# A change to a kernel

A Trainium2 kernel in Tile for eight cores. Each change is traced through the code before it is run; then its result is given, and at the end why.

## The inputs

From the reference program:

~~~python
kernel_name = 'mk_adj_preln_d2_adj_r2_d45499'
_drawn_inputs = setup_float32
def setup_float32(seed: int=0):
    np.random.seed(seed)
    _w = jnp.asarray
    def _rec_inputs():
        import jax
        import jax.numpy as jnp
        _gk = jax.random.key(0)
        x = -8.776e-05 + 1 * jax.random.normal(jax.random.fold_in(_gk, 1), (10000, 128), jnp.float32)
        _a = jax.random.bernoulli(jax.random.fold_in(_gk, 2), 0.0016, (10000, 10000))
        _a = jnp.logical_or(_a, jnp.eye(10000, dtype=bool))
        _af = _a.astype(jnp.float32)
        _af = _af * jax.random.uniform(jax.random.fold_in(_gk, 3), (10000, 10000), jnp.float32, 0.05, 1)
        adj = _af
        return (x, adj)
    x, adj = _rec_inputs()
    def _L0_gnn_setup():
        import jax, jax.numpy as jnp
        import numpy as np
        N_USER = 10000
        N_ITEM = 10000
        HID = 128
        key = jax.random.key(0)
        k1, k2, k3, k4, k5, k6, k7 = jax.random.split(key, 7)
        scale = 1.0 / np.sqrt(HID)
        return {'user_feat': jax.random.normal(k1, (N_USER, HID), dtype=jnp.float32), 'item_feat': jax.random.normal(k2, (N_ITEM, HID), dtype=jnp.float32), 'adj': jax.random.uniform(k3, (N_USER, N_ITEM), dtype=jnp.float32), 'W_item': jax.random.uniform(k4, (HID, HID), dtype=jnp.float32, minval=-scale, maxval=scale), 'b_item': jax.random.uniform(k5, (HID,), dtype=jnp.float32, minval=-scale, maxval=scale), 'W_user': jax.random.uniform(k6, (HID, HID), dtype=jnp.float32, minval=-scale, maxval=scale), 'b_user': jax.random.uniform(k7, (HID,), dtype=jnp.float32, minval=-scale, maxval=scale)}
    _L0_gnn_all = _L0_gnn_setup()
    _L0_gnn_in = {k: v for k, v in _L0_gnn_all.items() if k in ('item_feat', 'W_item', 'b_item', 'W_user', 'b_user')}
    del _L0_gnn_all
    def _L1_gnn_setup():
        import jax, jax.numpy as jnp
        import numpy as np
        key = jax.random.key(0)
        k1, k2, k3, k4 = jax.random.split(key, 4)
        N, F_in, F_out = (4096, 128, 128)
        x = jax.random.normal(k1, (N, F_in), dtype=jnp.float32)
        adj = jax.random.uniform(k2, (N, N), dtype=jnp.float32)
        lim = 1.0 / np.sqrt(F_in)
        W = jax.random.uniform(k3, (F_out, F_in), dtype=jnp.float32, minval=-lim, maxval=lim)
        b = jax.random.uniform(k4, (F_out,), dtype=jnp.float32, minval=-lim, maxval=lim)
        return {'x': x, 'adj': adj, 'W': W, 'b': b}
    _L1_gnn_all = _L1_gnn_setup()
    _L1_gnn_in = {k: v for k, v in _L1_gnn_all.items() if k in ('W', 'b')}
    del _L1_gnn_all
    return {'x': x, 'adj': adj, 'L0_gnn_item_feat': _L0_gnn_in['item_feat'], 'L0_gnn_W_item': _L0_gnn_in['W_item'], 'L0_gnn_b_item': _L0_gnn_in['b_item'], 'L0_gnn_W_user': _L0_gnn_in['W_user'], 'L0_gnn_b_user': _L0_gnn_in['b_user'], 'L1_gnn_W': _L1_gnn_in['W'], 'L1_gnn_b': _L1_gnn_in['b']}
def setup_float32(seed=0):
    import zlib
    import numpy as np
    out = dict(_drawn_inputs(seed))
    spreads = {}
    factors = {}
    for name, (base, spread) in spreads.items():
        noise = np.random.default_rng([zlib.crc32(name.encode()), seed]).standard_normal(out[name].shape)
        drawn = base * np.exp(spread * noise) if base else spread * noise
        out[name] = jnp.asarray(drawn.astype(out[name].dtype))
    for name, factor in factors.items():
        out[name] = (out[name] * factor).astype(out[name].dtype)
    return out
def setup_inputs():
    return {k: jnp.asarray(v).astype(jnp.bfloat16) for k, v in setup_float32(0).items()}
~~~

## The kernel

This version passes the check below.

~~~python
import contextlib
from concourse import mybir
from concourse.masks import make_identity
BF16 = mybir.dt.bfloat16
F32 = mybir.dt.float32
U32 = mybir.dt.uint32
ACT = mybir.ActivationFunctionType
ALU = mybir.AluOpType
F = 128
RP = 1250
G = 10
NROW = [128] * 9 + [98]
NK = [8] * 9 + [7]
EPS = 1e-5
GROUPS = [list(range(8))]
BANKS = [[0, 1, 2, 3], [4, 5, 6, 7], [8, 9]]
SHIPS = [[0, 1], [2, 3], [4, 5], [6, 7], [8], [9]]
CHUNKS = [(0, 1), (2, 3), (4,), (5, 6), (7, 8), (9,)]
N_BIG = 23
N_SMALL = 14
def input_shard_spec():
    rows = ("core_a", "core_b", "hbm")
    return {"x": (rows, None), "adj": (rows, None)}
def kernel(tc, ins, outs):
    nc = tc.nc
    x, adj, item = ins["x"], ins["adj"], ins["L0_gnn_item_feat"]
    ov = outs[0].rearrange("(r n) f -> r n f", r=8)
    mine = [nc.dram_tensor(f"mine{g}", [16, NK[g] * F], BF16) for g in range(G)]
    nout = [sum(NROW[g] for g in b) for b in SHIPS]
    mo = [nc.dram_tensor(f"mo{i}", [n, F], BF16) for i, n in enumerate(nout)]
    go = [nc.dram_tensor(f"go{i}", [8, n, F], BF16) for i, n in enumerate(nout)]
    with (
        tc.sbuf_pool(name="const", bufs=1) as cp,
        tc.sbuf_pool(name="adjb", bufs=N_BIG) as apb,
        tc.sbuf_pool(name="adjs", bufs=N_SMALL) as aps,
        tc.sbuf_pool(name="stage", bufs=3) as sp,
        tc.sbuf_pool(name="work", bufs=2) as wp,
        tc.psum_pool(name="acc0", bufs=2) as pa0,
        tc.psum_pool(name="acc1", bufs=1) as pa1,
        tc.psum_pool(name="psm", bufs=1) as psm,
    ):
        sup = cp.tile([128, 79, F], BF16, name="sup")
        itm = cp.tile([128, 79, F + 2], BF16, name="itm")
        with contextlib.ExitStack() as es:
            es.enter_context(tc.manual_schedule())
            def load(g, h):
                t = sp.tile([128, 2, 2500], BF16, name="stg")
                base = 128 * g + 64 * h
                n = min(64, RP - base)
                if n == 64:
                    av = adj[base:base + 64, :].rearrange("(b r) (q c) -> q r b c", b=2, q=4)
                    for q in range(4):
                        nc.sync.dma_start(out=t[32 * q:32 * q + 32, :, :], in_=av[q])
                else:
                    nc.gpsimd.memset(t[:, 1, :].bitcast(U32), 0)
                    av = adj[base:base + 32, :].rearrange("r (q c) -> q r c", q=4)
                    aw = adj[base + 32:base + n, :].rearrange("r (q c) -> q r c", q=4)
                    for q in range(4):
                        nc.sync.dma_start(out=t[32 * q:32 * q + n - 32, 1, :], in_=aw[q])
                    for q in range(4):
                        nc.sync.dma_start(out=t[32 * q:32 * q + 32, 0, :], in_=av[q])
                return t
            def new_tiles():
                return [(apb if len(c) > 1 else aps).tile([128, 4 * len(c), 128], U32,
                                                          name="adjB" if len(c) > 1 else "adjS") for c in CHUNKS]
            def flip(t, tiles, j, b):
                m = 32 * b
                c = CHUNKS[j]
                off = 64 * c[0]
                u = t[:, b % 2, :].bitcast(U32).rearrange("p (s u) -> p s u", s=2)
                if j < 5:
                    nc.vector.transpose(
                        tiles[j][:, :, m:m + 32],
                        u[:, :, off:off + 64 * len(c)].rearrange("p s (g c t) -> p g t s c", g=len(c), c=16, t=4))
                else:
                    nc.vector.transpose(
                        tiles[5][:, 0:3, m:m + 32],
                        u[:, :, off:off + 48].rearrange("p s (c t) -> p t s c", t=3))
                    nc.vector.transpose(
                        tiles[5][:, 3, :].bitcast(BF16)[:, m:m + 32],
                        t[:, b % 2, :].rearrange("p (s v) -> p s v", s=2)[:, :, 1234:1250])
            def lhs(tiles, k):
                if k == 78:
                    return tiles[5][:, 3, :].bitcast(BF16)[:, 0:128]
                c, i = k // 8, k % 8
                j = next(j for j, cc_ in enumerate(CHUNKS) if c in cc_)
                b = 4 * (c - CHUNKS[j][0]) + i // 2
                return tiles[j][:, b, :].bitcast(BF16).rearrange("p (m e) -> p m e", e=2)[:, :, i % 2]
            def slots(cols):
                return [k for c in cols for k in range(8 * c, 8 * c + NK[c])]
            adjT = {}
            st0 = [load(0, 0), load(0, 1)]
            iv = item.rearrange("(r o) f -> r o f", r=8)
            def load_item(g):
                k = 8 if g < 9 else 6
                nc.gpsimd.dma_start(
                    out=sup[:, 8 * g:8 * g + k, :],
                    in_=iv[:, 128 * g:128 * g + 16 * k, :].rearrange("r (c k) f -> r c (k f)", k=k))
            xt = cp.tile([128, G, F], BF16, name="xt")
            for g in range(4):
                load_item(g)
            ident = cp.tile([128, 128], BF16, name="ident")
            make_identity(nc, ident[:])
            nc.scalar.dma_start(out=xt[:, 0:9, :], in_=x[0:1152, :].rearrange("(g p) f -> p g f", p=128))
            nc.gpsimd.memset(xt[:, 9, :], 0.0)
            nc.scalar.dma_start(out=xt[0:98, 9, :], in_=x[1152:1250, :])
            for g in range(4, G):
                load_item(g)
            nc.gpsimd.dma_start(out=sup[:, 78, :], in_=iv[:, 1234:1250, :])
            wld = {}
            for wn in ("L0_gnn_W_item", "L0_gnn_W_user", "L1_gnn_W"):
                wld[wn] = cp.tile([128, 128], BF16, name=f"ld{wn}")
                nc.gpsimd.dma_start(out=wld[wn][:], in_=ins[wn][:, :])
            bias = {}
            for bn in ("L0_gnn_b_item", "L0_gnn_b_user", "L1_gnn_b"):
                t = cp.tile([128, F], BF16, name=f"B{bn}")
                nc.gpsimd.dma_start(out=t[:], in_=ins[bn].rearrange("(o f) -> o f", o=1)[:, :].to_broadcast([128, F]))
                bias[bn] = t
            ones = cp.tile([128, 128], BF16, name="ones")
            nc.gpsimd.memset(ones[:], 1.0 / 128)
            zero = cp.tile([128, 512], BF16, name="zero")
            nc.gpsimd.memset(zero[:], 0.0)
            epst = cp.tile([128, 1], F32, name="epst")
            nc.gpsimd.memset(epst[:], EPS)
            nc.gpsimd.dma_start(out=mine[9][:, :], in_=zero[0:112, 0:128])
            nc.vector.memset(itm[:, 0:78, F:F + 2], 1.0)
            tiles = new_tiles()
            adjT[0] = tiles
            def copy_item(g):
                k = 8 if g < 9 else 6
                nc.vector.tensor_copy(itm[:, 8 * g:8 * g + k, 0:F], sup[:, 8 * g:8 * g + k, :])
            def flips(bs, js):
                for b in bs:
                    for j in js:
                        flip(st0[b // 2], tiles, j, b)
            flips((0,), range(6))
            copy_item(0)
            flips((1,), range(6))
            copy_item(1)
            mv0 = cp.tile([128, G, 2], F32, name="mv0")
            for g in range(G):
                st = wp.tile([128, 6], F32, name="bst")
                nc.vector.bn_stats(st[:], xt[:, g, :])
                nc.vector.bn_aggr(mv0[:, g, :], st[:])
            rs0 = cp.tile([128, G], F32, name="rs0")
            nm0 = cp.tile([128, G], F32, name="nm0")
            nc.scalar.activation(rs0[:], mv0[:, :, 1], ACT.Sqrt, bias=epst[:])
            flips((2,), range(6))
            nc.vector.reciprocal(rs0[:], rs0[:])
            nc.vector.scalar_tensor_tensor(nm0[:], mv0[:, :, 0], -1.0, rs0[:], ALU.mult, ALU.mult)
            for j in range(6):
                flips((3,), (j,))
                if j < 3:
                    copy_item(2 + j)
            for g in range(5, G):
                copy_item(g)
            valid = cp.tile([128, 1], F32, name="valid")
            nc.vector.tensor_reduce(valid[:], ident[:].rearrange("p (a b) -> p a b", b=16)[:, :, 14:16],
                                    mybir.AxisListType.XY, ALU.add)
            nc.vector.tensor_scalar(itm[:, 78, 0:F], sup[:, 78, :], valid[:], None, ALU.mult)
            nc.vector.tensor_copy(itm[:, 78, F:F + 1], valid[:])
            def transposed(src, dst):
                pt = psm.tile([128, 128], BF16, name="ptr")
                nc.tensor.transpose(pt[:], src, ident[:])
                nc.scalar.copy(dst, pt[:])
            acc1 = [pa1.tile([128, len(b), F], F32, name=f"accb{i}") for i, b in enumerate(BANKS)]
            slot = {g: (acc1[i], j) for i, b in enumerate(BANKS) for j, g in enumerate(b)}
            for i, b in enumerate(BANKS):
                nc.tensor.matmul(acc1[i][:].rearrange("p j f -> p (j f)"), zero[:, 0:128], zero[:, 0:128 * len(b)],
                                 start=True, stop=True, skip_group_check=True)
            wT = {}
            for wn in wld:
                wT[wn] = cp.tile([128, 128], BF16, name=f"T{wn}")
                transposed(wld[wn][:], wT[wn][:])
            def layer0_mm(g, acc, cols):
                for k in slots(cols):
                    nc.tensor.matmul(acc[:], lhs(adjT[g], k), itm[:, k, 0:F + 1], start=(k == 0), stop=(k == 78))
            done = set()
            def layer1(r, c):
                bank, j = slot[r]
                done.add((r, c))
                for k in slots([c]):
                    nc.tensor.matmul(bank[:, j, :], lhs(adjT[r], k), sup[:, k, :],
                                     start=False, stop=(k == 78), skip_group_check=True)
            hTu = cp.tile([128, G, F], BF16, name="hTu")
            xs = cp.tile([128, G, F], F32, name="xs")
            dis = cp.tile([128, G], F32, name="dis")
            def pre(g):
                hr = wp.tile([128, F], BF16, name="hr")
                nc.scalar.activation(hr[:], xt[:, g, :], ACT.Relu, bias=nm0[:, g:g + 1], scale=rs0[:, g:g + 1])
                transposed(hr[:], hTu[:, g, :])
            def take(seq, n):
                for _ in range(min(n, len(seq))):
                    f, a = seq.pop(0)
                    f(*a)
            cc = es.enter_context(tc.collective(
                replica_groups=GROUPS, shared_outs=[sup[:]] + [t[:, :, :] for t in go], sems=G + len(SHIPS)))
            for g in range(G):
                fl = []
                acc = pa0.tile([128, F + 1], F32, name="acc")
                if g == 0:
                    layer0_mm(0, acc, (0, 1, 2, 3, 4))
                    pre(0)
                    layer0_mm(0, acc, (5, 6, 7, 8, 9))
                else:
                    layer0_mm(g, acc, range(G))
                if g + 1 < G:
                    s0, s1 = load(g + 1, 0), load(g + 1, 1)
                    adjT[g + 1] = nt = new_tiles()
                    fl = [(flip, (s0, nt, j, b)) for j in (0, 1, 3) for b in (0, 1)]
                    fl += [(flip, (s0, nt, j, b)) for j in (4, 2, 5) for b in (0, 1)]
                    fl += [(flip, (s1, nt, j, b)) for b in (2, 3) for j in range(6)]
                todo = [(layer1, (r, c)) for c in reversed(range(G)) for r in range(G)
                        if (r, c) not in done and max(r, c + 2) <= g]
                rsum = wp.tile([128, 1], F32, name="rsum")
                nc.scalar.copy(rsum[:], acc[:, F:F + 1])
                ag = wp.tile([128, F], BF16, name="ag")
                nc.scalar.copy(ag[:], acc[:, 0:F])
                dg = wp.tile([128, 128], BF16, name="dg")
                nc.gpsimd.tensor_scalar(dg[:], ident[:], rsum[:], None, ALU.mult)
                sq = wp.tile([128, 1], F32, name="sq")
                isz = wp.tile([128, 1], F32, name="isz")
                nc.gpsimd.tensor_scalar(isz[:], rsum[:], -1.0, None, ALU.is_equal)
                nc.gpsimd.tensor_scalar(sq[:], rsum[:], isz[:], 1.0, ALU.add, ALU.add)
                take(todo, 1)
                agT = wp.tile([128, 128], BF16, name="agT")
                transposed(ag[:], agT[:])
                rt = wp.tile([128, 2], F32, name="rt")
                nc.scalar.activation(rt[:, 0:1], sq[:], ACT.Sqrt)
                take(todo, 1)
                py = psm.tile([128, F], F32, name="py")
                nc.tensor.matmul(py[:], hTu[:, g, :], wT["L0_gnn_W_user"][:], start=True, stop=False)
                nc.tensor.matmul(py[:], ones[:], bias["L0_gnn_b_user"][:], start=False, stop=False)
                nc.tensor.matmul(py[:], dg[:], bias["L0_gnn_b_item"][:], start=False, stop=False)
                nc.tensor.matmul(py[:], agT[:], wT["L0_gnn_W_item"][:], start=False, stop=True)
                take(fl, 9 if g < 4 else 6)
                x1 = xs[:, g, :]
                nc.vector.scalar_tensor_tensor(x1, py[:], 0.0, xt[:, g, :], ALU.max, ALU.add)
                st = wp.tile([128, 6], F32, name="bst")
                nc.vector.bn_stats(st[:], x1)
                mv = wp.tile([128, 2], F32, name="bmv")
                nc.vector.bn_aggr(mv[:], st[:])
                nc.scalar.activation(rt[:, 1:2], mv[:, 1:2], ACT.Sqrt, bias=epst[:])
                take(fl, 0)
                ri = wp.tile([128, 2], F32, name="ri")
                nc.vector.reciprocal(ri[:], rt[:])
                nm = wp.tile([128, 1], F32, name="nm")
                nc.vector.scalar_tensor_tensor(nm[:], mv[:, 0:1], -1.0, ri[:, 1:2], ALU.mult, ALU.mult)
                nc.vector.scalar_tensor_tensor(dis[:, g:g + 1], isz[:], 0.0, ri[:, 0:1], ALU.is_equal, ALU.mult)
                hr = wp.tile([128, F], BF16, name="hr")
                nc.scalar.activation(hr[:], x1, ACT.Relu, bias=nm[:], scale=ri[:, 1:2])
                take(todo, 4)
                hT = wp.tile([128, 128], BF16, name="hT")
                transposed(hr[:], hT[:])
                take(todo, 1)
                ps = psm.tile([128, F], F32, name="ps")
                nc.tensor.matmul(ps[:], ones[:], bias["L1_gnn_b"][:], start=True, stop=False)
                nc.tensor.matmul(ps[:], hT[:], wT["L1_gnn_W"][:], start=False, stop=True)
                sd = wp.tile([128, F], BF16, name="sd")
                nc.scalar.activation(sd[:], ps[:], ACT.Copy, scale=dis[:, g:g + 1])
                if g < 9:
                    nc.scalar.dma_start(out=mine[g][:, :].rearrange("c (k f) -> (c k) f", k=8), in_=sd[:])
                else:
                    nc.scalar.dma_start(out=mine[g][:, 0:6 * F].rearrange("c (k f) -> c k f", k=6), in_=sd[0:96, :])
                    nc.scalar.dma_start(out=mine[g][14:16, 6 * F:7 * F], in_=sd[96:98, :])
                if g + 1 < G:
                    pre(g + 1)
                dst = sup[:, 8 * g:8 * g + NK[g], :].rearrange("p k f -> p (k f)")
                inc = cc.remote_dma_broadcast_einops(dst, mine[g][:, :], remote_sem=cc.sems[g],
                                                     repeat="R c f -> S (R c) f")
                cc.wait_inc(cc.sems[g], inc, acquire=[dst])
                take(fl, 6)
                nc.vector.scalar_tensor_tensor(xs[:, g, :], sd[:], dis[:, g:g + 1], x1, ALU.mult, ALU.add)
                take(fl, 99)
                take(todo, 99)
            for i, b in enumerate(SHIPS):
                fo = wp.tile([128, 2, F], BF16, name="fo")
                for j, r in enumerate(b):
                    for c in range(G):
                        if (r, c) not in done:
                            layer1(r, c)
                    bank, jj = slot[r]
                    nc.vector.scalar_tensor_tensor(fo[:, j, :], bank[:, jj, :], dis[:, r:r + 1], xs[:, r, :],
                                                   ALU.mult, ALU.add)
                n = NROW[b[0]]
                nc.scalar.dma_start(out=mo[i][:, :].rearrange("(j p) f -> p j f", p=n), in_=fo[0:n, 0:len(b), :])
                inc = cc.remote_dma_broadcast_einops(
                    go[i][:, :, :].rearrange("r n f -> (r n f)"), mo[i][:, :].rearrange("n f -> (n f)"),
                    remote_sem=cc.sems[G + i], repeat="R c -> S (R c)")
                cc.wait_inc(cc.sems[G + i], inc, acquire=[go[i][:, :, :]])
                b0 = 128 * b[0]
                nc.sync.dma_start(out=ov[:, b0:b0 + nout[i], :], in_=go[i][:, :, :])
~~~

## The check

Each version is built for the chip and then run in the instruction-level simulator with its race detector on. The run must end, and the outputs must be finite and agree with the reference within bounds. A version can fail by a data race, a semaphore race, a deadlock, NaN or inf, wrong values, a read of memory that it has not written, or a refusal by the build. The simulator fills memory that was never written with NaN and refuses most reads of bytes that still belong to an earlier tile. Tile gives a tile its slot at its first write; tiles of one tag take their slots in the order in which the code first writes them, while other ready work may be reordered; a deadlock over slots is found when the kernel is built.

## Change 1, to the kernel above

~~~diff
--- before.py
+++ after.py
@@ -14,9 +14,10 @@
 EPS = 1e-5
 GROUPS = [list(range(8))]
 BANKS = [[0, 1, 2, 3], [4, 5, 6, 7], [8, 9]]
-SHIPS = [[0, 1], [2, 3], [4, 5], [6, 7], [8], [9]]
+SHIPS = [[0, 4], [8, 1], [5, 2], [6, 3], [7], [9]]
 CHUNKS = [(0, 1), (2, 3), (4,), (5, 6), (7, 8), (9,)]
-N_BIG = 23
+N_BIG = 20
+EARLY = 18
 N_SMALL = 14
 def input_shard_spec():
     rows = ("core_a", "core_b", "hbm")
@@ -33,7 +34,7 @@
         tc.sbuf_pool(name="const", bufs=1) as cp,
         tc.sbuf_pool(name="adjb", bufs=N_BIG) as apb,
         tc.sbuf_pool(name="adjs", bufs=N_SMALL) as aps,
-        tc.sbuf_pool(name="stage", bufs=3) as sp,
+        tc.sbuf_pool(name="stage", bufs=4) as sp,
         tc.sbuf_pool(name="work", bufs=2) as wp,
         tc.psum_pool(name="acc0", bufs=2) as pa0,
         tc.psum_pool(name="acc1", bufs=1) as pa1,
@@ -49,8 +50,10 @@
                 n = min(64, RP - base)
                 if n == 64:
                     av = adj[base:base + 64, :].rearrange("(b r) (q c) -> q r b c", b=2, q=4)
-                    for q in range(4):
-                        nc.sync.dma_start(out=t[32 * q:32 * q + 32, :, :], in_=av[q])
+                    for b in (((0,), (1,)) if (g, h) == (0, 0) else ((0, 1),)):
+                        for q in range(4):
+                            nc.sync.dma_start(out=t[32 * q:32 * q + 32, b[0]:b[-1] + 1, :],
+                                              in_=av[q][:, b[0]:b[-1] + 1, :])
                 else:
                     nc.gpsimd.memset(t[:, 1, :].bitcast(U32), 0)
                     av = adj[base:base + 32, :].rearrange("r (q c) -> q r c", q=4)
@@ -96,25 +99,25 @@
                 nc.gpsimd.dma_start(
                     out=sup[:, 8 * g:8 * g + k, :],
                     in_=iv[:, 128 * g:128 * g + 16 * k, :].rearrange("r (c k) f -> r c (k f)", k=k))
-            xt = cp.tile([128, G, F], BF16, name="xt")
-            for g in range(4):
-                load_item(g)
             ident = cp.tile([128, 128], BF16, name="ident")
             make_identity(nc, ident[:])
-            nc.scalar.dma_start(out=xt[:, 0:9, :], in_=x[0:1152, :].rearrange("(g p) f -> p g f", p=128))
+            xt = cp.tile([128, G, F], BF16, name="xt")
             nc.gpsimd.memset(xt[:, 9, :], 0.0)
-            nc.scalar.dma_start(out=xt[0:98, 9, :], in_=x[1152:1250, :])
-            for g in range(4, G):
+            for g in range(5):
+                load_item(g)
+            nc.gpsimd.dma_start(out=xt[:, 0:9, :], in_=x[0:1152, :].rearrange("(g p) f -> p g f", p=128))
+            nc.gpsimd.dma_start(out=xt[0:98, 9, :], in_=x[1152:1250, :])
+            for g in range(5, G):
                 load_item(g)
             nc.gpsimd.dma_start(out=sup[:, 78, :], in_=iv[:, 1234:1250, :])
             wld = {}
             for wn in ("L0_gnn_W_item", "L0_gnn_W_user", "L1_gnn_W"):
                 wld[wn] = cp.tile([128, 128], BF16, name=f"ld{wn}")
-                nc.gpsimd.dma_start(out=wld[wn][:], in_=ins[wn][:, :])
+                nc.scalar.dma_start(out=wld[wn][:], in_=ins[wn][:, :])
             bias = {}
             for bn in ("L0_gnn_b_item", "L0_gnn_b_user", "L1_gnn_b"):
                 t = cp.tile([128, F], BF16, name=f"B{bn}")
-                nc.gpsimd.dma_start(out=t[:], in_=ins[bn].rearrange("(o f) -> o f", o=1)[:, :].to_broadcast([128, F]))
+                nc.scalar.dma_start(out=t[:], in_=ins[bn].rearrange("(o f) -> o f", o=1)[:, :].to_broadcast([128, F]))
                 bias[bn] = t
             ones = cp.tile([128, 128], BF16, name="ones")
             nc.gpsimd.memset(ones[:], 1.0 / 128)
@@ -133,10 +136,12 @@
                 for b in bs:
                     for j in js:
                         flip(st0[b // 2], tiles, j, b)
-            flips((0,), range(6))
+            flips((0, 1), range(6))
             copy_item(0)
-            flips((1,), range(6))
             copy_item(1)
+            flips((2, 3), range(6))
+            for g in range(2, 7):
+                copy_item(g)
             mv0 = cp.tile([128, G, 2], F32, name="mv0")
             for g in range(G):
                 st = wp.tile([128, 6], F32, name="bst")
@@ -145,15 +150,11 @@
             rs0 = cp.tile([128, G], F32, name="rs0")
             nm0 = cp.tile([128, G], F32, name="nm0")
             nc.scalar.activation(rs0[:], mv0[:, :, 1], ACT.Sqrt, bias=epst[:])
-            flips((2,), range(6))
+            copy_item(7)
             nc.vector.reciprocal(rs0[:], rs0[:])
             nc.vector.scalar_tensor_tensor(nm0[:], mv0[:, :, 0], -1.0, rs0[:], ALU.mult, ALU.mult)
-            for j in range(6):
-                flips((3,), (j,))
-                if j < 3:
-                    copy_item(2 + j)
-            for g in range(5, G):
-                copy_item(g)
+            copy_item(8)
+            copy_item(9)
             valid = cp.tile([128, 1], F32, name="valid")
             nc.vector.tensor_reduce(valid[:], ident[:].rearrange("p (a b) -> p a b", b=16)[:, :, 14:16],
                                     mybir.AxisListType.XY, ALU.add)
@@ -188,7 +189,7 @@
             def pre(g):
                 hr = wp.tile([128, F], BF16, name="hr")
                 nc.scalar.activation(hr[:], xt[:, g, :], ACT.Relu, bias=nm0[:, g:g + 1], scale=rs0[:, g:g + 1])
-                transposed(hr[:], hTu[:, g, :])
+                return hr
             def take(seq, n):
                 for _ in range(min(n, len(seq))):
                     f, a = seq.pop(0)
@@ -199,11 +200,8 @@
                 fl = []
                 acc = pa0.tile([128, F + 1], F32, name="acc")
                 if g == 0:
-                    layer0_mm(0, acc, (0, 1, 2, 3, 4))
-                    pre(0)
-                    layer0_mm(0, acc, (5, 6, 7, 8, 9))
-                else:
-                    layer0_mm(g, acc, range(G))
+                    transposed(pre(0)[:], hTu[:, 0, :])
+                layer0_mm(g, acc, range(G))
                 if g + 1 < G:
                     s0, s1 = load(g + 1, 0), load(g + 1, 1)
                     adjT[g + 1] = nt = new_tiles()
@@ -227,13 +225,18 @@
                 transposed(ag[:], agT[:])
                 rt = wp.tile([128, 2], F32, name="rt")
                 nc.scalar.activation(rt[:, 0:1], sq[:], ACT.Sqrt)
+                if g + 1 < G:
+                    hu = pre(g + 1)
                 take(todo, 1)
                 py = psm.tile([128, F], F32, name="py")
                 nc.tensor.matmul(py[:], hTu[:, g, :], wT["L0_gnn_W_user"][:], start=True, stop=False)
                 nc.tensor.matmul(py[:], ones[:], bias["L0_gnn_b_user"][:], start=False, stop=False)
                 nc.tensor.matmul(py[:], dg[:], bias["L0_gnn_b_item"][:], start=False, stop=False)
                 nc.tensor.matmul(py[:], agT[:], wT["L0_gnn_W_item"][:], start=False, stop=True)
-                take(fl, 9 if g < 4 else 6)
+                take(todo, 1)
+                if g + 1 < G:
+                    transposed(hu[:], hTu[:, g + 1, :])
+                take(fl, EARLY)
                 x1 = xs[:, g, :]
                 nc.vector.scalar_tensor_tensor(x1, py[:], 0.0, xt[:, g, :], ALU.max, ALU.add)
                 st = wp.tile([128, 6], F32, name="bst")
@@ -241,7 +244,7 @@
                 mv = wp.tile([128, 2], F32, name="bmv")
                 nc.vector.bn_aggr(mv[:], st[:])
                 nc.scalar.activation(rt[:, 1:2], mv[:, 1:2], ACT.Sqrt, bias=epst[:])
-                take(fl, 0)
+                take(fl, 4)
                 ri = wp.tile([128, 2], F32, name="ri")
                 nc.vector.reciprocal(ri[:], rt[:])
                 nm = wp.tile([128, 1], F32, name="nm")
@@ -249,7 +252,7 @@
                 nc.vector.scalar_tensor_tensor(dis[:, g:g + 1], isz[:], 0.0, ri[:, 0:1], ALU.is_equal, ALU.mult)
                 hr = wp.tile([128, F], BF16, name="hr")
                 nc.scalar.activation(hr[:], x1, ACT.Relu, bias=nm[:], scale=ri[:, 1:2])
-                take(todo, 4)
+                take(todo, len(todo) - (g < 5))
                 hT = wp.tile([128, 128], BF16, name="hT")
                 transposed(hr[:], hT[:])
                 take(todo, 1)
@@ -263,13 +266,11 @@
                 else:
                     nc.scalar.dma_start(out=mine[g][:, 0:6 * F].rearrange("c (k f) -> c k f", k=6), in_=sd[0:96, :])
                     nc.scalar.dma_start(out=mine[g][14:16, 6 * F:7 * F], in_=sd[96:98, :])
-                if g + 1 < G:
-                    pre(g + 1)
                 dst = sup[:, 8 * g:8 * g + NK[g], :].rearrange("p k f -> p (k f)")
                 inc = cc.remote_dma_broadcast_einops(dst, mine[g][:, :], remote_sem=cc.sems[g],
                                                      repeat="R c f -> S (R c) f")
                 cc.wait_inc(cc.sems[g], inc, acquire=[dst])
-                take(fl, 6)
+                take(fl, 99)
                 nc.vector.scalar_tensor_tensor(xs[:, g, :], sd[:], dis[:, g:g + 1], x1, ALU.mult, ALU.add)
                 take(fl, 99)
                 take(todo, 99)
@@ -288,5 +289,5 @@
                     go[i][:, :, :].rearrange("r n f -> (r n f)"), mo[i][:, :].rearrange("n f -> (n f)"),
                     remote_sem=cc.sems[G + i], repeat="R c -> S (R c)")
                 cc.wait_inc(cc.sems[G + i], inc, acquire=[go[i][:, :, :]])
-                b0 = 128 * b[0]
-                nc.sync.dma_start(out=ov[:, b0:b0 + nout[i], :], in_=go[i][:, :, :])
+                for j, r in enumerate(b):
+                    nc.sync.dma_start(out=ov[:, 128 * r:128 * r + n, :], in_=go[i][:, n * j:n * j + n, :])
~~~

### Trace

1. Hunks in order.
 - SHIPS is regrouped; N_BIG goes from 23 to 20; EARLY=18 is new; `stage` goes from 3 to 4 buffers.
 - `load(0,0)` is split by b.
 - `ident` and the `xt` memset move up; `xt` loads move to gpsimd; weight and bias loads move to scalar.
 - The prologue flips and `copy_item` calls are reordered.
 - `pre` returns `hr`, and its transpose is done by the caller, earlier.
 - `take` counts change: one extra `take(todo,1)`, EARLY, 4, `len(todo) - (g < 5)`, 99.
 - Output DMAs are split per row group.

2. Space. adjB is 8·128·4 = 4096 B, so three fewer save 12288 B. One more stg costs 2·2500·2 = 10000 B. The sum shrinks by about 2.3 KB, so no refusal arises here.

3. SHIPS. Row counts are 256, 256, 256, 256, 128, 98, as before, so `mo`, `go` and the 16 semaphores keep their sizes. For [8,1], `n` is 128; `mo` holds group 8 in rows 0–127 and group 1 in 128–255. The output writes `ov[:, 1024:1152]` from `go[:, 0:128]` and `ov[:, 128:256]` from `go[:, 128:256]`. For [9], n=98 writes 1152:1250. Every group appears once, so the output is fully covered. Both reads follow `cc.wait_inc(..., acquire=[go[i][:, :, :]])`.

4. PSUM at the tail. Groups 0 and 4 lie in acc1[0] and acc1[1]; group 1's last columns are accumulated in acc1[0] after group 0 was read, as before. Could PE collide with VectorE there? The Trainium skill's PSUM page makes a same-bank overlap an error. The accesses go through one tile, whose same-bank engine pairs Tile serializes. The layer1 matmuls use `start=False` after one zeroing `start=True` per bank, so reordering groups clears no bits.

5. Split load. For (0,0), b=(0,) gives `t[32q:32q+32, 0:1, :]` and b=(1,) gives `1:2`; otherwise `0:2`. Together they cover the tile, with equal shapes on both sides.

6. Moved loads. `memset(xt[:, 9, :])` precedes the 98-row DMA into the same bytes, a tracked write-after-write. `load_item` still runs for 0–4 and 5–9. `ident` is written before any transpose and before `valid`. Weights and biases go by plain HWDGE copies without a cast, which is legal.

7. Prologue. Flips cover b=0,1 then 2,3, each with six chunks. Copies are 0,1; 2..6; 7; 8; 9, each once; `copy_item(9)` covers slots 72–77, and 78 is written through `valid`. Does a remote write meet an uncopied item? The collective names `shared_outs=[sup[:]]` and is entered after all these readers in the code, so that ordering is untouched.

8. `pre`. At g=0 `hTu[:, 0, :]` is transposed before its py matmul; at step g `hTu[:, g+1, :]` is written, for g up to 8. At g=9 `hu` is neither written nor read. Tag `hr` with 2 buffers runs pre(0), pre(1), main(0), pre(2), main(1). pre(2) needs the slot of pre(1), whose transpose came in step 0. `ptr` has one buffer, and its ScalarE copy is queued before the Sqrt on `mv`, so PE is not held by VectorE there.

9. `take`. At g=0 the count is 0−1 = −1; `range(-1)` is empty. `fl` has 24 entries: 18, 4, then the remaining two by 99. Group g+1 is complete before `layer0_mm(g+1)`. An item that `(g < 5)` holds back is taken by the existing `take(todo, 1)` behind `transposed(hr[:], hT[:])`.

10. Big slots: can 20 deadlock? Four tiles per group; a chunk dies after its last layer1, and step g admits c ≤ g−2. Live before the flips: step 0 has 4, step 1 has 8, step 2 has 12, step 3 has 16. Step 3 fills to 20 and its todo (c=1, r=0..3) frees four (0,1) chunks, leaving 16. Step 4 fills to 20, then frees one: 19. Step 5 has one free; j=1, 3, 4 wait for three releases. Its first three todo items, (0,3), (1,3), (2,3), free exactly such chunks ahead of the flips. After step 5, 16 remain; step 6 fills to 20 and frees two.

11. Step 7 starts with 18: (5,6)×8, (7,8)×8, and group 7's (0,1) and (2,3). j=0 and j=1 take the two free slots; j=3 must wait for group 7's `(2,3)` or `(0,1)` to die. Those die at layer1(7,2) and layer1(7,0), near the end of the 13-item todo, which the code writes after the EARLY flips. Is this a cycle? On PE the queue is `layer0_mm(7)`, agT transpose, py, hu transpose, then `take(todo, len(todo) - 0)`, all before `transposed(hr[:], hT[:])`. None of it needs `x1` or later VectorE work of step 7: dg is gpsimd, ag and hu are ScalarE, and sup column 5 was shipped two steps before. PE therefore reaches layer1(7,0) while VectorE waits, and both slots open: 18+4−2 = 20, exactly enough. Had a todo item been held back behind hT, as `(g < 5)` does in early steps, the wait would close on itself; at g=7 it subtracts 0.

12. Step 8 starts full at 20. Group 9 needs four; todo begins (0,6), (1,6), (2,6), each freeing a (5,6) chunk since column 5 was done at step 7, and (3,6) follows without VectorE. It drains.

13. Small slots, 14. After step 5 they are full. At step 6, j=2 and j=5 wait for chunk (4,), freed by (0,4) and (1,4), the first todo items. Step 7 onwards has room.

14. Stage, 4 slots: the loads of group g+1 reuse the slots of group g−1, whose flips finished in step g−2. For step 8 the gpsimd memset of the partial half waits only on such old flips.

15. Weighing. Nothing found gives a wrong value or an unordered access. The riskiest place is step 7's flip of j=3, which takes a slot released by PE work written later in the code; `take(todo, len(todo) - (g < 5))` ahead of the hT transpose closes it. A slot allocator following code order strictly across engines would refuse it, but other ready work may go ahead. The forecast is a pass, with deadlock as the main remaining risk.

Verdict before the run: it passes the check (chance of passing: 72 in 100).

### Result

The version passed the check.

## Why change 1 passed

A near version deadlocked:

~~~text
concourse.bass_interp.DeadlockException: Deadlock detected!
Tile adjB_1895 (needed by I-1953, InstStreamTranspose from kernel.py::75) is waiting for a slot of tag 'adjB' (without tag= or offset=, a tile's tag is its name) of pool 'adjb' (bufs=20); all of that tag's slots are held by adjB_1150, adjB_1151, adjB_1382, adjB_1383, adjB_1627, adjB_1630, adjB_1631, adjB_179, adjB_180, adjB_1891, adjB_1892, adjB_1894, adjB_382, adjB_383, adjB_558, adjB_559, adjB_734, adjB_735, adjB_934, adjB_935.
If the tiles on a line above must be live at the same time, raise bufs= for their tag or give some of them another tag.
[cut]
~~~

From that version to this one:

~~~diff
--- before.py
+++ after.py
@@ -253,5 +253,5 @@
                 hr = wp.tile([128, F], BF16, name="hr")
                 nc.scalar.activation(hr[:], x1, ACT.Relu, bias=nm[:], scale=ri[:, 1:2])
-                take(todo, len(todo) - 1)
+                take(todo, len(todo) - (g < 5))
                 hT = wp.tile([128, 128], BF16, name="hT")
                 transposed(hr[:], hT[:])
~~~

The weak point is step `g == 7`. Eighteen adjB slots are live: chunks (5,6) and (7,8) of groups 0 to 7, plus group 7's (0,1) and (2,3). Group 8 needs four slots and finds two free. The other two open only after `layer1(7,2)` and `layer1(7,0)`, and (7,0) is the last of 13 todo items. The first flips of all four chunks, which take the slots, lie in `take(fl, EARLY)`, ahead of `x1` on VectorE.

`take(todo, len(todo) - (g < 5))` subtracts 0 here, so TensorE runs (7,0) before `transposed(hr[:], hT[:])`, which needs `x1`. The slot opens and VectorE goes on.

The near version's `take(todo, len(todo) - 1)` leaves (7,0) behind that transpose. VectorE waits for the slot, TensorE for `hr`, `hr` for `x1` behind the flip. Its message fits: adjB_1895 finds no slot while adjB_1627 is held and adjB_1891, adjB_1892 and adjB_1894 already have theirs. Each group's tiles are created in `CHUNKS` order and the numbers follow it, so these are group 8's j=4 waiting on group 7's chunk (0,1); group 7's (2,3) is missing from the list, so it was already released. The rule comes from the code and the message: a slot's last reader must not queue behind work that itself waits, through data or engine order, for the instruction that wants that slot.

The trace in hindsight. The forecast was right. Step 11 decided it: 18 live slots, 13 todo items, and 18+4−2 = 20, all recounted. Its remark that an item "held back behind hT" at this step would close the wait on itself is what the near version's run shows. No count is false, but step 15 names j=3 as the riskiest flip of step 7, while the message shows j=4 as the one that stuck: j=3 needs only `layer1(7,2)`, and j=4 needs `layer1(7,0)`. Step 10's "(c=1, r=0..3)" also leaves out (3,0), the item that frees group 3's chunk (0,1). The pass settles step 15's doubt about a "slot allocator following code order strictly": flips written before the releasing matmuls still got their slots. It also settles, for the build and simulator, the slot drains of steps 12 and 13. The PSUM sharing of step 4 is left to Tile's ordering and the simulator; on a chip it is not run.

To carry over. When a pool shrinks or slot-taking work moves earlier, count live slots per iteration and find the last reader that frees each needed slot. Then check that this reader is not queued behind an instruction that depends, by data or by engine order, on the work waiting for the slot.
